# A change to a kernel

A Trainium2 kernel in raw Bass. Each change is traced through the code before it is run; then its result is given, and at the end why.

## The inputs

From the reference program:

~~~python
kernel_name = 'mk_xattn_ffn_d1_seqx_r2_7ed6f2'
~~~

The reference program's inputs, by name, type and shape:

~~~text
x: float32 [16, 224, 512]
ctx_1024: float32 [16, 750, 512]
L0_xattn_Wq: float32 [512, 512]
L0_xattn_Wk: float32 [512, 512]
L0_xattn_Wv: float32 [512, 512]
L0_xattn_Wo: float32 [512, 512]
L0_ffn_W_sw: float32 [512, 8]
L0_ffn_b_sw: float32 [8]
L0_ffn_W1: float32 [8, 512, 2048]
L0_ffn_b1: float32 [8, 2048]
L0_ffn_W2: float32 [8, 2048, 512]
L0_ffn_b2: float32 [8, 512]
~~~

## The kernel

This version passes the check below. Parts that the changes do not touch are left out, as marked.

~~~python
from contextlib import ExitStack
import concourse.bass as bass
from concourse import mybir
ALU = mybir.AluOpType
ACT = mybir.ActivationFunctionType
AX_X = mybir.AxisListType.X
F32 = mybir.dt.float32
F32R = mybir.dt.float32r
BF16 = mybir.dt.bfloat16
I32 = mybir.dt.int32
U32 = mybir.dt.uint32
P = 128
EPS = 1e-5
STRETCH = 2.0 ** 0.5 / 1.41421
NOWHERE = 65536.0
C_ID, C_LOW, C_ONE, C_BASE, C_RANK, C_TOK, C_END = 0, 128, 240, 352, 368, 384, 386
def wait_alone(eng, sem, count, settled):
    if not isinstance(count, int):
        count = eng.compute_val(count)
        eng.wait_ge(settled, 1)
    eng.wait_ge(sem, count)
def later(eng, sem, count):
    if not (isinstance(count, int) and count <= 0):
        eng.wait_ge(sem, count)
MID_LINKS = 30
class Links:
    def __init__(self, eng, sem):
        self.eng, self.sem, self.base, self.n = eng, sem, 0, 0
    def __call__(self, instruction):
        instruction.then_inc(self.sem, 1)
        self.n += 1
    def count(self):
        return self.base + self.n
    def done(self):
        self.eng.wait_ge(self.sem, self.count())
class Shapes:
    def __init__(self, x, ctx_t, w1, w2):
        self.B, self.L, self.D = x.shape
        self.S = ctx_t.shape[3]
        self.H, self.HD = 16, 32
        self.E, self.CH = w1.shape[0], w1.shape[1]
# ... lines 42 to 44 left out
        self.CAP = self.T // self.E
        self.TP = 112
        self.NT = self.L // self.TP
        self.KC = self.D // P
        self.SP = 125
        self.NS = self.S // self.SP
        self.G = self.H // 4
        self.HALF = self.S // 2
def whole(nc, sh, x, ctx_t, wk_t, wv_t, wq_t, wo_t, w_sw, b_sw, w1, w2, b1, b2, consts, table, xrows, loads, out):
    B, L, D, S, KC, G, NS, TP, NT = sh.B, sh.L, sh.D, sh.S, sh.KC, sh.G, sh.NS, sh.TP, sh.NT
    SP, HALF, HD, E, CAP, T = sh.SP, sh.HALF, sh.HD, sh.E, sh.CAP, sh.T
    NI = G * NS
    SCALE = float(HD) ** -0.5
    KQ = 12 * 16
    PV, PB = 3, 5
    CH, FC = sh.CH, sh.FC
    NST = CAP // TP
    NF = FC // P
    FT = CH * NF
    with ExitStack() as ctx:
        def sb(name, shape, dt=F32):
            return ctx.enter_context(nc.sbuf_tensor(name, shape, dt))
        def sem(name):
            return ctx.enter_context(nc.semaphore(name))
        ps_s = ctx.enter_context(nc.psum_tensor("ps_scores", [P, 2, 2, 512], F32))
        ps_h = ctx.enter_context(nc.psum_tensor("ps_four", [P, 4, 512], F32))
        ps_o, ps_a, ps_b, ps_c = (ps_h[:, n, :] for n in range(4))
        ps_y = ps_s[:].rearrange("p a b n -> p (a b) n")
# ... lines 73 to 76 left out
        low16 = sb("low16", [TP, TP], BF16)
# ... lines 78 to 102 left out
        hot = sb("hot", [TP, NT, E])
        hot16 = sb("hot16", [TP, NT, E], BF16)
        sgp = sb("sgp", [TP, NT, E])
        sgn = sb("sgn", [TP, NT, E])
# ... lines 107 to 113 left out
        blank = sb("blank", [P, T // P], I32)
        b1_sb = sb("b1_sb", [P, E, FT])
        b1s = sb("b1s", [P, E, FT])
        gelu_first = sb("gelu_first", [TP, NT])
        tok = sb("tok", [TP, NST], I32)
        tok_next = sb("tok_next", [TP, NST], I32)
        def over(stack, name, shape, dt=F32):
            return stack.enter_context(nc.sbuf_tensor(name, shape, dt))
        def gap(stack, name, size):
            over(stack, name, [P, size])
        with ExitStack() as past:
            w_hl = {n: over(past, f"w{n}_hl", [P, 2, KC, D], F32R) for n in "qvk"}
            w_hl["o"] = wo_hl
            ctx_hl = over(past, "ctx_hl", [P, 2, KC, S], F32R)
            v_sb = over(past, "v_sb", [P, NS, D])
            kq_hl = over(past, "kq_hl", [P, 2, 2, 4 * L], F32R)
            q_st = over(past, "q_st", [P, 4, G, L], F32R)
            k_st = over(past, "k_st", [P, 2, 4, S], F32R)
            probs = over(past, "probs", [P, PB, 4, L])
        w1_raw = over(ctx, "w1_raw", [P, 4, KC, FC])
        w2_raw = over(ctx, "w2_raw", [P, 4, NF, D])
        w1_hl = over(ctx, "w1_hl", [P, 2, 2, KC, FC], F32R)
        w2_hl = over(ctx, "w2_hl", [P, 2, 2, NF, D], F32R)
        y_side = over(ctx, "y_side", [P, KC, CAP])
        gap(ctx, "gap_ctx", 2 * KC * S - 4 * NF * D - KC * CAP)
        xs_in = over(ctx, "xs_in", [TP, NST, D])
        hid = over(ctx, "hid", [P, 2, CAP])
        gap(ctx, "gap_v", NS * D - NST * D - 2 * CAP)
        hid_hl = over(ctx, "hid_hl", [P, 4, 2, CAP], F32R)
        xs_hl = over(ctx, "xs_hl", [P, 2, KC, CAP], F32R)
        res = over(ctx, "res", [TP, NST, D])
        res_b = over(ctx, "res_b", [TP, NST, D])
        b2_sb = over(ctx, "b2_sb", [TP, 1, D])
        gap(ctx, "gap_k", 8 * S - (2 * NST + 1) * D)
        y_sb = over(ctx, "y_sb", [TP, NST, D])
        cst_in, router_in = sem("cst_in"), sem("router_in")
        w_in = [sem(f"w_in{i}") for i in range(10)]
        raw_in = [sem(f"raw_in{k}") for k in range(4)]
        x_in_s = sem("x_in_s")
        xres_in = sem("xres_in")
        kst_in = [sem("kst_in0"), sem("kst_in1")]
        qst_in = sem("qst_in")
        xrows_kept, out_kept, numbered = sem("xrows_kept"), sem("out_kept"), sem("numbered")
        k_proj, v_proj, q_proj = sem("k_proj"), sem("v_proj"), sem("q_proj")
        xn_turned, wo_out, x2_turned = sem("xn_turned"), sem("wo_out"), sem("x2_turned")
        logits_out, pos_out = sem("logits_out"), sem("pos_out")
        scores_out, pv_out = sem("scores_out"), sem("pv_out")
        w_hi, w_lo = sem("w_hi"), sem("w_lo")
        ctx_hi, ctx_lo, first_hi = sem("ctx_hi"), sem("ctx_lo"), sem("first_hi")
        k_hi, k_lo, q_hi, q_lo = sem("k_hi"), sem("k_lo"), sem("q_hi"), sem("q_lo")
        xnt_hi, xnt_lo, o_hi, o_lo = sem("xnt_hi"), sem("xnt_lo"), sem("o_hi"), sem("o_lo")
# ... lines 165 to 169 left out
        counts_read = sem("counts_read")
        blank_set = sem("blank_set")
        var1_ready, var2_ready = sem("var1_ready"), sem("var2_ready")
        rstd1_ready, rstd2_ready = sem("rstd1_ready"), sem("rstd2_ready")
        xn_ready, x2_ready, xn2_ready = sem("xn_ready"), sem("x2_ready"), sem("xn2_ready")
        z_ready, hot_ready, rows_ready = sem("z_ready"), sem("hot_ready"), sem("rows_ready")
        rows_scaled, placed = sem("rows_scaled"), sem("placed")
        dve_link, pool_link = sem("dve_link"), sem("pool_link")
        xs_in_s, res_in, b2_in = sem("xs_in_s"), sem("res_in"), sem("b2_in")
        tok_in, tok_kept, blanked = sem("tok_in"), sem("tok_kept"), sem("blanked")
        b1_in = sem("b1_in")
        w1_in = [sem(f"w1_in{i}") for i in range(4)]
        w2_in = [sem(f"w2_in{i}") for i in range(4)]
        stored = sem("stored")
        b1_scaled = sem("b1_scaled")
        xs_turned, xs_hi, xs_lo = sem("xs_turned"), sem("xs_hi"), sem("xs_lo")
        w1_hi, w1_lo, w2_hi, w2_lo = sem("w1_hi"), sem("w1_lo"), sem("w2_hi"), sem("w2_lo")
        h_out, gelu_done, h_hi, h_lo = sem("h_out"), sem("gelu_done"), sem("h_hi"), sem("h_lo")
        y_chunk, y_ready = sem("y_chunk"), sem("y_ready")
        y_kept, y_turned = sem("y_kept"), sem("y_turned")
        res_ready = sem("res_ready")
        ident = cst[0:TP, C_ID:C_ID + TP]
        three = ((0, 0), (0, 1), (1, 0))
        def as_weights(t, dims):
            return t.rearrange(f"p {dims} -> p ({dims})")[:, 0:KC * D].rearrange("p (c d) -> p c d", d=D)
        HALVES = (slice(0, D // 2), slice(D // 2, D))
        ALL = slice(0, KC)
        as_halves = raw[:].rearrange("p a s -> p (a s)")[:, 0:KC * D // 2].rearrange("p (c d) -> p c d", d=D // 2)
        W_STEPS = tuple(("k", slice(k, k + 1), HALVES[0], v_sb[:, k:k + 1, HALVES[0]]) for k in range(KC))
        W_STEPS += tuple(("q", ALL, cols, as_weights(rows_all[:], "a b")[:, :, cols]) for cols in HALVES)
        W_STEPS += tuple(("v", slice(k, k + 2), slice(0, D), as_weights(probs[:], "a b c")[:, k:k + 2, :]) for k in (0, 2))
# ... lines 201 to 204 left out
        K_BUF, Q_BUF = (0, 0, 1, 0), 1
        def ctx_raw(k, first=False):
            if first and k >= 2:
                return aside[:, KC * D + (k - 2) * S:KC * D + (k - 1) * S]
            return raw[:, k, :] if k < 2 else (x_in_all, x_res_all)[k - 2][:].rearrange("p i d -> p (i d)")[:, 0:S]
        def k_bank(b, g, h):
            if isinstance(b, int) and b == 0 and g == 1:
                return (ps_c, ps_o)[h]
            return ((ps_a, ps_b), (ps_b, ps_c), (ps_b, ps_a), (ps_c, ps_a))[g][h]
        def o_out(g):
            return ps_o if g < G - 1 else ps_c
        def v_bank(b, t):
            if isinstance(b, int) and b == 0:
                return (ps_a, ps_b, ps_c)[t % 3]
            return (ps_b, ps_c, ps_a, ps_a, ps_b, ps_c)[t]
        turn_bank, q_bank = (ps_b, ps_c), (ps_a, ps_b)
        first_turn = (ps_s[:, 0, 0, :], ps_s[:, 1, 0, :])
        x2_bank = (ps_a, ps_c)
        o_bank = (ps_c, ps_a)
        def hold(eng, s, count):
            wait_alone(eng, s, count, mhalf_set)
        def after(eng, s, count):
            if not (isinstance(count, int) and count <= 0):
                hold(eng, s, count)
        def x_rows(b):
            return x[b].rearrange("(i p) d -> p i d", p=TP)
        def slot_tokens(e):
            return table.rearrange("(e i p) o -> e p (i o)", e=E, p=TP)[e]
        block = ctx.enter_context(nc.Block())
        @block.sync
        def _(sp):
            sources = {"k": wk_t, "q": wq_t, "v": wv_t, "o": wo_t}
            def load_weights(n):
                name, chunks, cols, place = W_STEPS[n]
                sp.dma_start(place, sources[name][:, chunks, cols]).then_inc(w_in[n], 16)
            for k in range(KC):
                load_weights(W_K + k)
                sp.dma_start(ctx_raw(k, True), ctx_t[0, k]).then_inc(raw_in[k], 16)
                if k == 2:
                    sp.dma_start(x_in, x_rows(0)).then_inc(x_in_s, 16)
# ... lines 245 to 251 left out
            def stack_k(b, g):
                hold(sp, k_hi, 8 * b + 2 * g + 2)
                after(sp, scores_out, NI * b + NS * (g - 1))
                for s, part in enumerate((0, 0, 1)):
                    if part == 1:
                        hold(sp, k_lo, 8 * b + 2 * g + 2)
                    for j in range(4):
                        sp.dma_start(k_st[32 * s:32 * s + 32, g % 2, j, :].bitcast(F32),
                                     kq_hl[32 * j:32 * j + 32, K_BUF[g], part, 0:S].bitcast(F32)).then_inc(kst_in[g % 2], 16)
            def stack_q(b):
                hold(sp, q_lo, 2 * b + 2)
                after(sp, scores_out, NI * b)
                for j in range(4):
                    for s, part in enumerate((0, 1, 0)):
                        sp.dma_start(q_st[32 * s:32 * s + 32, j, :, :].rearrange("p g l -> p (g l)").bitcast(F32),
                                     kq_hl[32 * j:32 * j + 32, Q_BUF, part, :].bitcast(F32)).then_inc(qst_in, 16)
            def body(b, last=False, first=False):
                if first:
# ... lines 270 to 275 left out
                    hold(sp, w_lo, W_O)
                else:
                    stack_q(b)
                    stack_k(b, 0)
# ... lines 280 to 293 left out
                stack_k(b, 3)
                if not last:
                    hold(sp, xn_turned, 2 * b + 4)
                    sp.dma_start(ctx_raw(2), ctx_t[b + 1, 2]).then_inc(raw_in[2], 16)
                if not last:
                    hold(sp, ctx_lo, 4 * b + 8)
                sp.dma_start(x_res, x_rows(b)).then_inc(xres_in, 16)
            body(0, first=True)
            with sp.Fori(1, B - 1) as b:
                body(b)
            body(B - 1, last=True)
            def load_chunk(e, c):
                if not (isinstance(e, int) and e == 0 and c < 4):
                    hold(sp, w1_lo, CH * e + c - 3)
                    hold(sp, w2_lo, CH * e + c - 3)
                sp.dma_start(w1_raw[:, c % 4], w1[e, c]).then_inc(w1_in[c % 4], 16)
                sp.dma_start(w2_raw[:, c % 4], w2[e, c]).then_inc(w2_in[c % 4], 16)
            def load_tokens(e):
                after(sp, tok_kept, e)
                sp.dma_start(tok_next[:], slot_tokens(e), allow_slow_non_contiguous=True).then_inc(tok_in, 16)
            def load_bias(e):
                after(sp, res_ready, e)
                sp.dma_start(b2_sb[:, 0, :], b2[e].partition_broadcast(TP)).then_inc(b2_in, 16)
            hold(sp, q_proj, 2 * B)
            hold(sp, v_proj, NS * B)
            for c in range(4):
                load_chunk(0, c)
            sp.dma_start(b1_sb[:], b1).then_inc(b1_in, 16)
            hold(sp, scores_out, NI * B)
            load_bias(0)
            load_chunk(0, 4)
            hold(sp, numbered, 16 + 16 * NT * B)
            load_tokens(0)
            def expert(e, first=False, last=False):
                for c in range(5 if first else 4, CH):
                    load_chunk(e, c)
                    if c == 5 and not last:
                        load_tokens(e + 1)
                if not last:
                    for c in range(4):
                        load_chunk(e + 1, c)
                    load_bias(e + 1)
            expert(0, first=True)
            with sp.Fori(1, E - 1) as e:
                expert(e)
            expert(E - 1, last=True)
        @block.gpsimd
        def _(pool):
            link = Links(pool, pool_link)
            nc.gpsimd.memset(mhalf[:], -0.5).then_inc(mhalf_set, 1)
            def split_hi(b):
                first = isinstance(b, int) and b == 0
                for k in range(2 if first else 0, KC):
                    hold(pool, raw_in[k], 16 * (b + 1))
                    if k == 0:
                        after(pool, k_proj, 8 * b)
                    nc.gpsimd.tensor_copy(ctx_hl[:, 0, k, :], ctx_raw(k, first)).then_inc(ctx_hi, 2 if first else 1)
            def inverse_std(ready, done, mv, var, rstd, n):
                hold(pool, ready, n + 1)
                link(nc.gpsimd.tensor_scalar(var[:], mv[:, :, 1], EPS, None, ALU.add))
                hold(pool, pool_link, link.count())
                nc.gpsimd.tensor_tensor(rstd[:], var[:], mhalf[:], ALU.pow).then_inc(done, 1)
            def token_rows(r):
                return slice(r * L, (r + 1) * L) if isinstance(r, int) else bass.ds(r * L, L)
            def scatter(r):
                hold(pool, rows_scaled, NT * (r + 1))
# ... lines 360 to 375 left out
            def body(b, first=False, last=False):
                if not first:
                    inverse_std(var2_ready, rstd2_ready, mv2, var2, rstd2, b - 1)
                if not last:
                    inverse_std(var1_ready, rstd1_ready, mv1, var1, rstd1, b + 1)
                if not last:
                    split_hi(b + 1)
                if not first:
                    scatter(b - 1)
# ... lines 385 to 397 left out
            def gather(e, dst, src, index, done):
                for i in range(NST):
                    pool.indirect_dma_start(
                        out=dst[:, i, :], out_offset=None, in_=src,
                        in_offset=bass.IndirectOffsetOnAxis(ap=index[:, i:i + 1].bitcast(U32), axis=0),
                        bounds_check=T - 1, oob_is_err=False).then_inc(done, 16)
            def gather_slots(e):
                hold(pool, tok_in, 16 * (e + 1))
                after(pool, xs_turned, KC * e)
                gather(e, xs_in, xrows, tok_next, xs_in_s)
            def store(e):
                for i in range(NST):
                    hold(pool, y_ready, NST * (e + 1) + i + 1)
                    pool.indirect_dma_start(
                        out=out, out_offset=bass.IndirectOffsetOnAxis(ap=tok[:, i:i + 1].bitcast(U32), axis=0),
                        in_=y_sb[:, i, :], in_offset=None, bounds_check=T - 1, oob_is_err=False).then_inc(stored, 16)
            def expert(e, first=False, last=False):
                if not first:
                    store(e - 1)
                    hold(pool, stored, 16 * NST * e)
                hold(pool, xs_in_s, 16 * NST * (e + 1))
                nc.gpsimd.tensor_copy(tok[:], tok_next[:]).then_inc(tok_kept, 1)
                hold(pool, tok_kept, e + 1)
                gather(e, res, out, tok, res_in)
                if not last:
                    gather_slots(e + 1)
                hold(pool, res_in, 16 * NST * (e + 1))
                hold(pool, b2_in, 16 * (e + 1))
                nc.gpsimd.tensor_tensor(res_b[:], res[:], b2_sb[:, 0:1, :].broadcast_to([TP, NST, D]),
                                        ALU.add).then_inc(res_ready, 1)
# ... lines 428 to 438 left out
        def _(act):
            def weights(n):
                name, chunks, cols, place = W_STEPS[n]
                act.wait_ge(w_in[n], 16)
                nc.scalar.copy(w_hl[name][:, 0, chunks, cols], place).then_inc(w_hi, 1)
            act.wait_ge(mhalf_set, 1)
            nc.scalar.activation(sgp[:, :, 0], mhalf[:], ACT.Sigmoid)
            for n in range(W_K, W_K + KC):
                weights(n)
            def k_split(b, g, h):
                if h == 0:
                    if g == 0:
                        later(act, kst_in[1], KQ * 2 * b)
                    elif g == 1:
                        act.wait_ge(kst_in[0], KQ * (2 * b + 1))
                    elif g == 2:
                        act.wait_ge(qst_in, KQ * (b + 1))
                    else:
                        act.wait_ge(kst_in[1], KQ * (2 * b + 1))
                act.wait_ge(k_proj, 8 * b + 2 * g + h + 1)
                bank = k_bank(b, g, h)
                nc.scalar.copy(kq_hl[:, K_BUF[g], 0, h * HALF:(h + 1) * HALF], bank[:, h:h + HALF]).then_inc(k_hi, 1)
            def turned(b, i, source, done, sem_in):
                act.wait_ge(sem_in, 2 * b + i + 1)
                dst = tok_hl[:, 0, :, i * TP:(i + 1) * TP]
                nc.scalar.copy(dst, source[:, 0:KC * TP].rearrange("p (c t) -> p c t", t=TP)).then_inc(done, 1)
            def values(b, t):
                act.wait_ge(v_proj, NS * b + t + 1)
                nc.scalar.copy(v_sb[0:SP, t, :], v_bank(b, t)[0:SP, :]).then_inc(v_ready, 1)
            def queries(b, i):
                act.wait_ge(q_proj, 2 * b + i + 1)
                if i == 0 and not (isinstance(b, int) and b == 0):
                    act.wait_ge(kst_in[0], KQ * 2 * b)
                nc.scalar.activation(kq_hl[:, Q_BUF, 0, 2 * L * i:2 * L * (i + 1)], q_bank[i][:, 0:2 * L],
                                     ACT.Copy, scale=SCALE).then_inc(q_hi, 1)
            def sigmoid(b, i):
                act.wait_ge(scores_out, NI * b + i + 1)
                nc.scalar.activation(probs[0:SP, i % PB].rearrange("p (a h) l -> p a (h l)", a=2),
                                     ps_s[0:SP, i % 2, :, 0:2 * L], ACT.Sigmoid).then_inc(probs_ready, 1)
            def attended(b, g):
                act.wait_ge(pv_out, NI * b + NS * (g + 1))
                nc.scalar.copy(o_hl[:, 0, g, :], o_out(g)[:, 0:L]).then_inc(o_hi, 1)
            def router(r):
                act.wait_ge(z_ready, r + 1)
                nc.scalar.activation(sgp[:], zed[:], ACT.Sigmoid).then_inc(router_sig, 1)
                nc.scalar.activation(sgn[:], zed[:], ACT.Sigmoid, scale=-1.0).then_inc(router_sig, 1)
            def body(b, first=False, last=False):
                if first:
# ... lines 487 to 502 left out
                    for t in (2, 3, 4, 5):
                        values(b, t)
                else:
                    k_split(b, 0, 1)
                    for t in (0, 1, 2):
# ... lines 508 to 519 left out
                        turned(b - 1, i, x2_bank[i], x2t_hi, x2_turned)
                    if not first and i == 9:
                        router(b - 1)
                    if not last and i == 11:
                        turned(b + 1, 0, turn_bank[0], xnt_hi, xn_turned)
                        turned(b + 1, 1, turn_bank[1], xnt_hi, xn_turned)
                    if not last and i in (15, 20):
                        queries(b + 1, i // 20)
                if not last:
                    k_split(b + 1, 0, 0)
                attended(b, G - 1)
            def split_w1(e, c):
                act.wait_ge(w1_in[c % 4], 16 * (2 * e + c // 4 + 1))
                if not (isinstance(e, int) and e == 0 and c < 2):
                    act.wait_ge(h_out, FT * e + NF * (c - 1))
                nc.scalar.copy(w1_hl[:, c % 2, 0], w1_raw[:, c % 4]).then_inc(w1_hi, 1)
            def split_w2(e, c):
                act.wait_ge(w2_in[c % 4], 16 * (2 * e + c // 4 + 1))
                if not (isinstance(e, int) and e == 0 and c < 2):
                    act.wait_ge(y_chunk, CH * e + c - 1)
                nc.scalar.copy(w2_hl[:, c % 2, 0], w2_raw[:, c % 4]).then_inc(w2_hi, 1)
            def split_slots(e):
                for k in range(KC):
                    act.wait_ge(xs_turned, KC * e + k + 1)
                    nc.scalar.copy(xs_hl[:, 0, k, :], ps_h[:, k, 0:CAP]).then_inc(xs_hi, 1)
            def keep_outputs(e):
                act.wait_ge(y_chunk, CH * (e + 1))
                for k in range(KC):
                    if k == 0 and not (isinstance(e, int) and e == 0):
                        act.wait_ge(y_turned, e)
                    nc.scalar.copy(y_side[:, k, :], ps_y[:, k, 0:CAP]).then_inc(y_kept, 1)
            def gelu(e, f):
                act.wait_ge(h_out, FT * e + f + 1)
                if not (isinstance(e, int) and e == 0 and f < 2):
                    act.wait_ge(h_lo, FT * e + f - 1)
                nc.scalar.activation(hid[:, f % 2, :], ps_h[:, f % 4, 0:CAP], ACT.Gelu,
                                     bias=b1s[:, e, f:f + 1],
                                     scale=STRETCH).then_inc(gelu_done, 1)
            def expert(e, first=False, last=False):
                for c in range(CH):
                    if not (last and c == CH - 1) and not (first and c == 0):
                        split_w1(e + (c + 1) // CH, (c + 1) % CH)
                    if c == 0 and not first:
                        keep_outputs(e - 1)
                    for f in (NF * c, NF * c + 1):
                        gelu(e, f)
                    if c == CH - 1 and not last:
                        split_slots(e + 1)
                    if not (last and c == CH - 1) and not (first and c == 0):
                        split_w2(e + (c + 1) // CH, (c + 1) % CH)
            body(0, first=True)
            with act.Fori(1, B - 1) as b:
                body(b)
            body(B - 1, last=True)
            act.wait_ge(k_proj, 8 * B)
            act.wait_ge(v_proj, NS * B)
            for c in range(2):
                split_w1(0, c)
# ... lines 578 to 580 left out
            router(B - 1)
            act.wait_ge(b1_in, 16)
            nc.scalar.activation(b1s[:], b1_sb[:], ACT.Copy, scale=STRETCH).then_inc(b1_scaled, 1)
            act.wait_ge(b1_scaled, 1)
            nc.scalar.activation(gelu_first[:], mhalf[:], ACT.Gelu)
            split_slots(0)
            expert(0, first=True)
            with act.Fori(1, E - 1) as e:
                expert(e)
            expert(E - 1, last=True)
            keep_outputs(E - 1)
        @block.vector
        def _(dve):
            v = nc.vector
            link = Links(dve, dve_link)
            def less(dst, whole, hi, scale=None):
                if scale is None:
                    return v.tensor_tensor(dst, whole, hi.bitcast(F32), ALU.subtract)
                return v.scalar_tensor_tensor(out=dst, in0=whole, scalar=scale, in1=hi.bitcast(F32),
                                              op0=ALU.mult, op1=ALU.subtract)
            v.memset(cum[:], 0.0).then_inc(counts_read, 1)
            v.memset(blank[:], int(NOWHERE)).then_inc(blank_set, 1)
            def split_lo(b, chunks=range(KC)):
                for k in chunks:
                    dve.wait_ge(ctx_hi, 4 * b + k + 1)
                    less(ctx_hl[:, 1, k, :], ctx_raw(k), ctx_hl[:, 0, k, :]).then_inc(ctx_lo, 1)
            def norm_stats(src, st, mv, ready, waits=()):
                for s, c in waits:
                    later(dve, s, c)
                for i in range(NT):
                    link(v.bn_stats(st[:, i, :], src(i)))
                hold(dve, dve_link, link.count())
                for i in range(NT):
                    ins = v.bn_aggr(mv[:, i, :], st[:, i, :])
                    if i < NT - 1:
                        link(ins)
                    else:
                        ins.then_inc(ready, 1)
            def norm1_stats(b):
                norm_stats(lambda i: x_in[:, i, :], st1, mv1, var1_ready, ((x_in_s, 16 * (b + 1)),))
            def norm1(b):
                dve.wait_ge(rstd1_ready, b + 1)
                for i in range(NT):
                    v.tensor_scalar(x_in[:, i, :], x_in[:, i, :], mv1[:, i, 0:1], rstd1[:, i:i + 1],
                                    ALU.subtract, ALU.mult).then_inc(xn_ready, 1)
            def k_split(b, g, h):
                dve.wait_ge(k_hi, 8 * b + 2 * g + h + 1)
                cols = slice(h * HALF, (h + 1) * HALF)
                less(kq_hl[:, K_BUF[g], 1, cols], k_bank(b, g, h)[:, h:h + HALF],
                     kq_hl[:, K_BUF[g], 0, cols]).then_inc(k_lo, 1)
            def turned(b, i, source, ready, done):
                dve.wait_ge(ready, 2 * b + i + 1)
                cols = slice(i * TP, (i + 1) * TP)
                less(tok_hl[:, 1, :, cols], source[:, 0:KC * TP].rearrange("p (c t) -> p c t", t=TP),
                     tok_hl[:, 0, :, cols]).then_inc(done, 1)
            def queries(b, i):
                dve.wait_ge(q_hi, 2 * b + i + 1)
                cols = slice(2 * L * i, 2 * L * (i + 1))
                less(kq_hl[:, Q_BUF, 1, cols], q_bank[i][:, 0:2 * L], kq_hl[:, Q_BUF, 0, cols], SCALE).then_inc(q_lo, 1)
            def attended(b, g):
                dve.wait_ge(o_hi, G * b + g + 1)
                less(o_hl[:, 1, g, :], o_out(g)[:, 0:L], o_hl[:, 0, g, :]).then_inc(o_lo, 1)
            def residual(r, i, banks=o_bank):
                if i == 0:
                    dve.wait_ge(xres_in, 16 * (r + 1))
                dve.wait_ge(wo_out, 2 * r + i + 1)
                v.tensor_tensor(rows[:, i, D:2 * D], banks[i][0:TP, 0:D], x_res[:, i, :],
                                ALU.add).then_inc(x2_ready, 1)
            def norm2_stats(r):
                norm_stats(lambda i: rows[:, i, D:2 * D], st2, mv2, var2_ready, ((x2_ready, 2 * r + 2),))
            def norm2(r):
                dve.wait_ge(rstd2_ready, r + 1)
                later(dve, out_kept, 16 * r)
                later(dve, xrows_kept, 16 * r)
                for i in range(NT):
                    v.tensor_scalar(xn2[:, i, :], rows[:, i, D:2 * D], mv2[:, i, 0:1], rstd2[:, i:i + 1],
                                    ALU.subtract, ALU.mult).then_inc(xn2_ready, 1)
            def wide(t, n=E):
                return t[:, :, None].broadcast_to([TP, NT, n])
# ... lines 660 to 663 left out
            def choose(r, bank):
# ... lines 665 to 678 left out
                link.done()
                v.tensor_tensor(hot16[:], cand[:], wide(best), ALU.is_equal).then_inc(hot_ready, 1)
                link(v.tensor_tensor(hot[:], cand[:], wide(best), ALU.is_equal))
            def scale_tokens(r):
# ... lines 683 to 702 left out
            def final(i):
                return v.scalar_tensor_tensor(out=xn2[:, i, :], in0=rows[:, i, 0:D], scalar=dropped[:, i:i + 1],
                                              in1=rows[:, i, D:2 * D], op0=ALU.mult, op1=ALU.add)
# ... lines 706 to 731 left out
            def weights(n):
                name, chunks, cols, place = W_STEPS[n]
                dve.wait_ge(w_hi, n + 1)
                less(w_hl[name][:, 1, chunks, cols], place, w_hl[name][:, 0, chunks, cols]).then_inc(w_lo, 1)
            for k in range(KC):
                weights(W_K + k)
                if k < 2:
                    dve.wait_ge(raw_in[k], 16)
                    v.tensor_copy(ctx_hl[:, 0, k, :], ctx_raw(k, True)).then_inc(first_hi, 1)
                    dve.wait_ge(first_hi, k + 1)
                else:
                    dve.wait_ge(ctx_hi, 2 * (k - 1))
                less(ctx_hl[:, 1, k, :], ctx_raw(k, True), ctx_hl[:, 0, k, :]).then_inc(ctx_lo, 1)
            def last_tables():
                dve.wait_ge(cst_in, 16)
                dve.wait_ge(router_in, 32)
                v.memset(sw_hl[:].bitcast(I32), 0).then_inc(prep, 1)
                dve.wait_ge(prep, 1)
                v.tensor_copy(sw_hl[:, :, 0:E], sw_raw[:]).then_inc(prep, 1)
                dve.wait_ge(prep, 2)
                less(sw_hl[:, :, E:2 * E], sw_raw[:], sw_hl[:, :, 0:E]).then_inc(prep, 1)
                v.tensor_copy(low16[:], cst[0:TP, C_LOW:C_LOW + TP]).then_inc(prep, 1)
                v.tensor_copy(one16[:], cst[0:TP, C_ONE:C_ONE + TP]).then_inc(prep, 1)
            def body(b, first=False, last=False):
# ... lines 756 to 811 left out
                attended(b, 3)
            def split_w1(e, c):
                dve.wait_ge(w1_hi, CH * e + c + 1)
                less(w1_hl[:, c % 2, 1], w1_raw[:, c % 4], w1_hl[:, c % 2, 0]).then_inc(w1_lo, 1)
            def split_w2(e, c):
                dve.wait_ge(w2_hi, CH * e + c + 1)
                less(w2_hl[:, c % 2, 1], w2_raw[:, c % 4], w2_hl[:, c % 2, 0]).then_inc(w2_lo, 1)
            def split_slots(e):
                for k in range(KC):
                    dve.wait_ge(xs_hi, KC * e + k + 1)
                    less(xs_hl[:, 1, k, :], ps_h[:, k, 0:CAP], xs_hl[:, 0, k, :]).then_inc(xs_lo, 1)
            def split_hidden(e, f):
                dve.wait_ge(gelu_done, FT * e + f + 1)
                if not (isinstance(e, int) and e == 0 and f < 4):
                    dve.wait_ge(y_chunk, CH * e + f // 2 - 1)
                v.tensor_copy(hid_hl[:, f % 4, 0, :], hid[:, f % 2, :]).then_inc(h_hi, 1)
                dve.wait_ge(h_hi, FT * e + f + 1)
                less(hid_hl[:, f % 4, 1, :], hid[:, f % 2, :], hid_hl[:, f % 4, 0, :]).then_inc(h_lo, 1)
            def results(e):
                dve.wait_ge(y_chunk, CH * (e + 1))
                dve.wait_ge(y_kept, KC * (e + 1))
                dve.wait_ge(y_turned, e + 1)
                dve.wait_ge(res_ready, e + 1)
                for i in range(NST):
                    v.scalar_tensor_tensor(out=y_sb[:, i, :], in0=ps_y[0:TP, i, :], scalar=1.0 / STRETCH,
                                           in1=res_b[:, i, :], op0=ALU.mult, op1=ALU.add).then_inc(y_ready, 1)
            def expert(e, first=False, last=False):
                for c in range(CH):
                    if not (last and c == CH - 1) and not (first and c == 0):
                        split_w1(e + (c + 1) // CH, (c + 1) % CH)
                    for f in (NF * c, NF * c + 1):
                        split_hidden(e, f)
                    if c == 0 and not first:
                        results(e - 1)
                    if c == CH - 1 and not last:
                        split_slots(e + 1)
                    if not (last and c == CH - 1) and not (first and c == 0):
                        split_w2(e + (c + 1) // CH, (c + 1) % CH)
            body(0, first=True)
            start = link.n
            with dve.Fori(1, B - 1) as b:
# ... lines 853 to 855 left out
            link.base, link.n = start + MID_LINKS * (B - 2), 0
            body(B - 1, last=True)
            split_w1(0, 0)
            split_w2(0, 0)
# ... lines 860 to 872 left out
            dve.wait_ge(probs_ready, NI * B)
            for i in range(NST):
                v.memset(ps_y[:, i, :], 0.0).then_inc(y_ready, 1)
            split_slots(0)
            expert(0, first=True)
            with dve.Fori(1, E - 1) as e:
                expert(e)
# ... lines 880 to 882 left out
        def _(pe):
# ... lines 884 to 908 left out
            def project_v(b, t):
                for k in range(KC):
                    if isinstance(b, int) and b == 0 and t == 0:
                        pe.wait_ge(w_lo, W_V + k // 2 + 1)
                    for n, (a, c) in enumerate(three):
                        last = mm(v_bank(b, t)[0:SP, :], ctx_hl[:, a, k, t * SP:(t + 1) * SP], w_hl["v"][:, c, k, :],
                                  start=(k == 0 and n == 0), stop=(k == KC - 1 and n == 2))
                last.then_inc(v_proj, 1)
            def project_q(b, i, parts=(0, 1)):
                for part in parts:
                    g = 2 * i + part
                    for k in range(KC):
                        for n, (a, c) in enumerate(three):
                            last = mm(q_bank[i][:, part * L:(part + 1) * L], w_hl["q"][:, a, k, g * P:(g + 1) * P],
                                      tok_hl[:, c, k, :], start=(k == 0 and n == 0), stop=(k == KC - 1 and n == 2))
                if 1 in parts:
                    last.then_inc(q_proj, 1)
            def project_o(r, i, bank):
                for g in range(G):
                    for n, (a, c) in enumerate(three):
                        last = mm(bank[0:TP, :], o_hl[:, a, g, i * TP:(i + 1) * TP], w_hl["o"][:, c, g, :],
                                  start=(g == 0 and n == 0), stop=(g == G - 1 and n == 2))
                last.then_inc(wo_out, 1)
            def turn(src, i, bank, done):
                for k in range(KC):
                    last = nc.tensor.transpose(bank[:, k * TP:(k + 1) * TP], src[:, i, k * P:(k + 1) * P], ident)
                last.then_inc(done, 1)
# ... lines 936 to 947 left out
            def attend(b, i, last=False):
                g, t = divmod(i, NS)
                if i == 0:
                    pe.wait_ge(v_ready, NS * (b + 1))
                if t == 0:
                    if g < G - 1:
# ... lines 954 to 962 left out
            Q_AT = (14, 15, 17, 20)
            def route(r, bank):
                pe.wait_ge(x2t_lo, 2 * r + 2)
                for i in range(NT):
                    for k in range(KC):
                        for a in (0, 1):
                            last = mm(bank[0:TP, i * P:(i + 1) * P], tok_hl[:, a, k, i * TP:(i + 1) * TP],
                                      sw_hl[:, k, :], start=(k == 0 and a == 0), stop=(k == KC - 1 and a == 1))
                last.then_inc(logits_out, 1)
            def count(r, bank):
                pe.wait_ge(hot_ready, r + 1)
                bank = bank[:, 2 * L:512]
                mm(bank[0:TP, 0:E], low16[:], hot16[:, 0, :], start=True, stop=True)
                mm(bank[0:TP, E:2 * E], low16[:], hot16[:, 1, :], start=True, stop=False)
                mm(bank[0:TP, E:2 * E], one16[:], hot16[:, 0, :], start=False, stop=True)
                mm(bank[0:TP, 2 * E:3 * E], one16[:], hot16[:, 0, :], start=True, stop=False)
                mm(bank[0:TP, 2 * E:3 * E], one16[:], hot16[:, 1, :], start=False, stop=True).then_inc(pos_out, 1)
            def body(b, first=False, last=False):
                if first:
# ... lines 982 to 1002 left out
                else:
# ... lines 1004 to 1015 left out
                    project_v(b, 2)
                    pe.wait_ge(v_ready, NS * b + 1)
                    project_k(b, 1, 0)
                    pe.wait_ge(v_ready, NS * b + 2)
                    project_k(b, 1, 1)
                    pe.wait_ge(v_ready, NS * b + 3)
                    project_v(b, 3)
                    pe.wait_ge(k_lo, 8 * b + 3)
# ... lines 1024 to 1026 left out
                for i in range(NI):
                    scores(b, i)
                    if not first:
                        if i == 0:
                            pe.wait_ge(v_ready, NS * b + 4)
                            pe.wait_ge(xn2_ready, 2 * b - 1)
                            turn(xn2, 0, x2_bank[0], x2_turned)
                            pe.wait_ge(v_ready, NS * b + 5)
                        if i == 1:
                            pe.wait_ge(v_ready, NS * b + 6)
                            pe.wait_ge(xn2_ready, 2 * b)
                            turn(xn2, 1, x2_bank[1], x2_turned)
# ... lines 1039 to 1078 left out
                for n in range(NI - PV, NI):
                    attend(b, n)
            body(0, first=True)
            pe.wait_ge(w_lo, W_O + 1)
            pe.wait_ge(prep, 5)
            with pe.Fori(1, B - 1) as b:
                body(b)
            body(B - 1, last=True)
            r = B - 1
            pe.wait_ge(k_lo, 8 * B)
            pe.wait_ge(o_lo, G * B)
            project_o(r, 0, ps_b)
            project_o(r, 1, ps_a)
            pe.wait_ge(xn2_ready, 2 * r + 1)
            turn(xn2, 0, ps_c, x2_turned)
            pe.wait_ge(xn2_ready, 2 * r + 2)
            turn(xn2, 1, ps_b, x2_turned)
            route(r, ps_a)
            count(r, ps_c)
            def turn_slots(e):
                pe.wait_ge(xs_in_s, 16 * NST * (e + 1))
                for k in range(KC):
                    if not (isinstance(e, int) and e == 0):
                        pe.wait_ge(gelu_done, FT * e - KC + k + 1)
                    for i in range(NST):
                        last = nc.tensor.transpose(ps_h[:, k, i * TP:(i + 1) * TP], xs_in[:, i, k * P:(k + 1) * P], ident)
                    last.then_inc(xs_turned, 1)
            def hidden(e, c, tiles=NST, later=0):
                n_slots = tiles * TP
                pe.wait_ge(w1_lo, CH * e + c + 1 + later)
                for m in range(NF):
                    f = NF * c + m
                    if c < 2:
                        pe.wait_ge(xs_lo, KC * (e + 1))
                    else:
                        pe.wait_ge(gelu_done, FT * e + f - 3 + NF * later)
                    for k in range(KC):
                        for n, (a, d) in enumerate(three):
                            last = mm(ps_h[:, f % 4, 0:n_slots], w1_hl[:, c % 2, a, k, m * P:(m + 1) * P],
                                      xs_hl[:, d, k, 0:n_slots], start=(k == 0 and n == 0), stop=(k == KC - 1 and n == 2))
                    last.then_inc(h_out, 1)
            def outputs(e, c, tiles, parts=range(NF), later=0):
                if 0 in parts:
                    pe.wait_ge(w2_lo, CH * e + c + 1 + later)
                for m in parts:
                    f = NF * c + m
                    pe.wait_ge(h_lo, FT * e + f + 1 + NF * later)
                    for i in range(1 if tiles == 1 else KC):
                        if f == 0:
                            pe.wait_ge(y_ready, NST * e + i + 1)
                        for n, (a, d) in enumerate(three):
                            if tiles == 1:
                                out_rows, left, right = ps_y[0:TP, 0, :], hid_hl[:, f % 4, a, 0:TP], w2_hl[:, c % 2, d, m, :]
                            else:
                                out_rows = ps_y[:, i, 0:tiles * TP]
                                left = w2_hl[:, c % 2, d, m, i * P:(i + 1) * P]
                                right = hid_hl[:, f % 4, a, 0:tiles * TP]
                            last = mm(out_rows, left, right, start=(f == 0 and n == 0), stop=(f == FT - 1 and n == 2),
                                      skip_group_check=True)
                            if tiles == 1 and f == FT - 1 and n == 1:
                                last.then_inc(y_turned, 1)
                if NF - 1 in parts:
                    last.then_inc(y_chunk, 1)
            def turn_outputs(e, tiles):
                pe.wait_ge(y_kept, KC * (e + 1))
                for i in range(tiles):
                    for k in range(KC):
                        last = nc.tensor.transpose(ps_y[0:TP, i, k * P:(k + 1) * P], y_side[:, k, i * TP:(i + 1) * TP],
                                                   cst[:, C_ID:C_ID + P])
                last.then_inc(y_turned, 1)
            def arm(e, tiles, last):
                for c in range(2):
                    hidden(e, c + 1, tiles)
                    outputs(e, c, tiles)
                with pe.Fori(0, (CH - 4) // 2) as p:
                    for c in range(2, 4):
                        hidden(e, c + 1, tiles, 2 * p)
                        outputs(e, c, tiles, later=2 * p)
                hidden(e, CH - 1, tiles)
                outputs(e, CH - 2, tiles, (0,))
                if not last:
                    turn_slots(e + 1)
                outputs(e, CH - 2, tiles, (1,))
                outputs(e, CH - 1, tiles)
                if not last:
                    hidden(e + 1, 0)
                if tiles > 1:
                    turn_outputs(e, tiles)
            def expert(e, last=False):
                load = pe.value_load(loads[0:1, bass.ds(e, 1)])
                with pe.If(load <= TP):
                    arm(e, 1, last)
                with pe.Else():
                    with pe.If(load <= 3 * TP):
                        arm(e, 3, last)
                    with pe.Else():
                        arm(e, NST, last)
            turn_slots(0)
            hidden(0, 0)
            pe.wait_ge(loads_ready, 1)
            with pe.Fori(0, E - 1) as e:
                expert(e)
            expert(E - 1, last=True)
def cross_attention_experts(nc, x, ctx_t, wq_t, wk_t, wv_t, wo_t, w_sw, b_sw, w1, b1, w2, b2, consts, out):
    sh = Shapes(x, ctx_t, w1, w2)
    table = nc.dram_tensor("table", (sh.T, 1), I32, kind="Internal").ap()
    xrows = nc.dram_tensor("xrows", (sh.T, sh.D), F32, kind="Internal").ap()
    out_rows = out.rearrange("b l d -> (b l) d")
    with nc.sbuf_tensor("loads", [1, sh.E], I32) as loads:
        whole(nc, sh, x, ctx_t, wk_t, wv_t, wq_t, wo_t, w_sw, b_sw, w1, w2, b1, b2, consts, table, xrows, loads, out_rows)
def _constants(tokens_per_tile, experts, capacity):
    import numpy as np
    tp = tokens_per_tile
    c = np.zeros((P, C_END), np.float32)
    c[:, C_ID:C_ID + P] = np.eye(P)
    c[:tp, C_LOW:C_LOW + tp] = np.triu(np.ones((tp, tp)), 1)
    c[:tp, C_ONE:C_ONE + tp] = 1
    c[:, C_BASE:C_BASE + 2 * experts] = np.tile(np.arange(experts) * capacity, 2)
    c[:, C_RANK:C_RANK + 2 * experts] = np.tile(experts - np.arange(experts), 2)
    c[:, C_TOK] = np.arange(P)
    c[:, C_TOK + 1] = np.arange(P) + tp
    return c
def kernel(x, ctx_1024, L0_xattn_Wq, L0_xattn_Wk, L0_xattn_Wv, L0_xattn_Wo, L0_ffn_W_sw, L0_ffn_b_sw,
           L0_ffn_W1, L0_ffn_b1, L0_ffn_W2, L0_ffn_b2):
# ... lines 1203 to 1205 left out
    B, L, D = x.shape
    S = ctx_1024.shape[1]
    E, _, F = L0_ffn_W1.shape
    KC, CH = D // P, F // 256
    def columns(w):
        return np.asarray(w).T.reshape(KC, P, -1).transpose(1, 0, 2)
    arrays = {
        "x": np.asarray(x),
# ... lines 1214 to 1226 left out
    ins = {n: nc.dram_tensor(n, a.shape, mybir.dt.from_np(a.dtype), kind="ExternalInput").ap() for n, a in arrays.items()}
    out = nc.dram_tensor("out", (B, L, D), F32, kind="ExternalOutput").ap()
# ... lines 1229 to 1232 left out
~~~

## The check

Each version is built for the chip and then run in the instruction-level simulator with its race detector on. The run must end, and the outputs must be finite and agree with the reference within bounds. A version can fail by a data race, a semaphore race, a deadlock, NaN or inf, wrong values, a read of memory that it has not written, or a refusal by the build. The simulator fills memory that was never written with NaN and refuses most reads of bytes that still belong to an earlier tile. The race detector takes semaphore waits and drains, with what follows from them, as order. Queue order serves between TensorE's matmuls and transposes, except in the row-tile case below; on another engine it does not order a compute instruction's write after an earlier compute instruction's read, whatever the distance. It also counts as data races, when nothing orders them, two engines on one PSUM bank and 32-partition quadrant, reads included; two matmuls from different row tiles of one tiling mode into one bank and quadrant; and two Pool instructions in which different Q7 cores both read or both write the same 16 partitions, the cores being counted from each operand's start partition. A wait on an engine's compute instruction covers its earlier compute instructions. Most reads of SBUF or PSUM bytes last written under another tensor's name are refused, padding included.

## Change 1, to the kernel above

~~~diff
--- before.py
+++ after.py
@@ -137,15 +137,16 @@
         y_side = over(ctx, "y_side", [P, KC, CAP])
         gap(ctx, "gap_ctx", 2 * KC * S - 4 * NF * D - KC * CAP)
         xs_in = over(ctx, "xs_in", [TP, NST, D])
-        hid = over(ctx, "hid", [P, 2, CAP])
-        gap(ctx, "gap_v", NS * D - NST * D - 2 * CAP)
+        gap(ctx, "gap_v", NS * D - NST * D)
         hid_hl = over(ctx, "hid_hl", [P, 4, 2, CAP], F32R)
         xs_hl = over(ctx, "xs_hl", [P, 2, KC, CAP], F32R)
         res = over(ctx, "res", [TP, NST, D])
         res_b = over(ctx, "res_b", [TP, NST, D])
         b2_sb = over(ctx, "b2_sb", [TP, 1, D])
-        gap(ctx, "gap_k", 8 * S - (2 * NST + 1) * D)
+        xs_one = over(ctx, "xs_one", [P, KC, TP])
+        gap(ctx, "gap_k", 8 * S - (2 * NST + 1) * D - KC * TP)
         y_sb = over(ctx, "y_sb", [TP, NST, D])
+        hid = over(ctx, "hid", [P, 4, CAP])
         cst_in, router_in = sem("cst_in"), sem("router_in")
         w_in = [sem(f"w_in{i}") for i in range(10)]
         raw_in = [sem(f"raw_in{k}") for k in range(4)]
@@ -182,7 +183,7 @@
         w2_in = [sem(f"w2_in{i}") for i in range(4)]
         stored = sem("stored")
         b1_scaled = sem("b1_scaled")
-        xs_turned, xs_hi, xs_lo = sem("xs_turned"), sem("xs_hi"), sem("xs_lo")
+        xs_turned, xs_hi, xs_lo, xs_kept = sem("xs_turned"), sem("xs_hi"), sem("xs_lo"), sem("xs_kept")
         w1_hi, w1_lo, w2_hi, w2_lo = sem("w1_hi"), sem("w1_lo"), sem("w2_hi"), sem("w2_lo")
         h_out, gelu_done, h_hi, h_lo = sem("h_out"), sem("gelu_done"), sem("h_hi"), sem("h_lo")
         y_chunk, y_ready = sem("y_chunk"), sem("y_ready")
@@ -306,6 +307,7 @@
                 if not (isinstance(e, int) and e == 0 and c < 4):
                     hold(sp, w1_lo, CH * e + c - 3)
                     hold(sp, w2_lo, CH * e + c - 3)
+                    hold(sp, y_chunk, CH * e + c - 3)
                 sp.dma_start(w1_raw[:, c % 4], w1[e, c]).then_inc(w1_in[c % 4], 16)
                 sp.dma_start(w2_raw[:, c % 4], w2[e, c]).then_inc(w2_in[c % 4], 16)
             def load_tokens(e):
@@ -321,9 +323,9 @@
             sp.dma_start(b1_sb[:], b1).then_inc(b1_in, 16)
             hold(sp, scores_out, NI * B)
             load_bias(0)
-            load_chunk(0, 4)
             hold(sp, numbered, 16 + 16 * NT * B)
             load_tokens(0)
+            load_chunk(0, 4)
             def expert(e, first=False, last=False):
                 for c in range(5 if first else 4, CH):
                     load_chunk(e, c)
@@ -532,15 +534,18 @@
                 act.wait_ge(w1_in[c % 4], 16 * (2 * e + c // 4 + 1))
                 if not (isinstance(e, int) and e == 0 and c < 2):
                     act.wait_ge(h_out, FT * e + NF * (c - 1))
+                    act.wait_ge(w1_lo, CH * e + c - 1)
                 nc.scalar.copy(w1_hl[:, c % 2, 0], w1_raw[:, c % 4]).then_inc(w1_hi, 1)
             def split_w2(e, c):
                 act.wait_ge(w2_in[c % 4], 16 * (2 * e + c // 4 + 1))
                 if not (isinstance(e, int) and e == 0 and c < 2):
                     act.wait_ge(y_chunk, CH * e + c - 1)
+                    act.wait_ge(w2_lo, CH * e + c - 1)
                 nc.scalar.copy(w2_hl[:, c % 2, 0], w2_raw[:, c % 4]).then_inc(w2_hi, 1)
             def split_slots(e):
                 for k in range(KC):
                     act.wait_ge(xs_turned, KC * e + k + 1)
+                    nc.scalar.copy(xs_one[:, k, :], ps_h[:, k, 0:TP]).then_inc(xs_kept, 1)
                     nc.scalar.copy(xs_hl[:, 0, k, :], ps_h[:, k, 0:CAP]).then_inc(xs_hi, 1)
             def keep_outputs(e):
                 act.wait_ge(y_chunk, CH * (e + 1))
@@ -550,9 +555,10 @@
                     nc.scalar.copy(y_side[:, k, :], ps_y[:, k, 0:CAP]).then_inc(y_kept, 1)
             def gelu(e, f):
                 act.wait_ge(h_out, FT * e + f + 1)
-                if not (isinstance(e, int) and e == 0 and f < 2):
-                    act.wait_ge(h_lo, FT * e + f - 1)
-                nc.scalar.activation(hid[:, f % 2, :], ps_h[:, f % 4, 0:CAP], ACT.Gelu,
+                if not (isinstance(e, int) and e == 0 and f < 4):
+                    act.wait_ge(h_lo, FT * e + f - 3)
+                    act.wait_ge(y_chunk, CH * e + f // 2 - 1)
+                nc.scalar.activation(hid[:, f % 4, :], ps_h[:, f % 4, 0:CAP], ACT.Gelu,
                                      bias=b1s[:, e, f:f + 1],
                                      scale=STRETCH).then_inc(gelu_done, 1)
             def expert(e, first=False, last=False):
@@ -824,9 +830,9 @@
                 dve.wait_ge(gelu_done, FT * e + f + 1)
                 if not (isinstance(e, int) and e == 0 and f < 4):
                     dve.wait_ge(y_chunk, CH * e + f // 2 - 1)
-                v.tensor_copy(hid_hl[:, f % 4, 0, :], hid[:, f % 2, :]).then_inc(h_hi, 1)
+                v.tensor_copy(hid_hl[:, f % 4, 0, :], hid[:, f % 4, :]).then_inc(h_hi, 1)
                 dve.wait_ge(h_hi, FT * e + f + 1)
-                less(hid_hl[:, f % 4, 1, :], hid[:, f % 2, :], hid_hl[:, f % 4, 0, :]).then_inc(h_lo, 1)
+                less(hid_hl[:, f % 4, 1, :], hid[:, f % 4, :], hid_hl[:, f % 4, 0, :]).then_inc(h_lo, 1)
             def results(e):
                 dve.wait_ge(y_chunk, CH * (e + 1))
                 dve.wait_ge(y_kept, KC * (e + 1))
@@ -1103,6 +1109,35 @@
                     for i in range(NST):
                         last = nc.tensor.transpose(ps_h[:, k, i * TP:(i + 1) * TP], xs_in[:, i, k * P:(k + 1) * P], ident)
                     last.then_inc(xs_turned, 1)
+            def loaded(e, c, w_in, passed):
+                pe.wait_ge(w_in[c % 4], 16 * (2 * e + c // 4 + 1 + passed))
+            def hidden_whole(e, c, later=0, passed=0):
+                loaded(e, c, w1_in, passed)
+                pe.wait_ge(xs_kept, KC * (e + 1))
+                for m in range(NF):
+                    f = NF * c + m
+                    if c < 2:
+                        pe.wait_ge(xs_lo, KC * (e + 1))
+                    else:
+                        pe.wait_ge(gelu_done, FT * e + f - 3 + NF * later)
+                    for k in range(KC):
+                        last = mm(ps_h[:, f % 4, 0:TP], w1_raw[:, c % 4, k, m * P:(m + 1) * P], xs_one[:, k, :],
+                                  start=(k == 0), stop=(k == KC - 1))
+                    last.then_inc(h_out, 1)
+            def outputs_whole(e, c, parts=range(NF), later=0, passed=0):
+                if 0 in parts:
+                    loaded(e, c, w2_in, passed)
+                for m in parts:
+                    f = NF * c + m
+                    pe.wait_ge(gelu_done, FT * e + f + 1 + NF * later)
+                    if f == 0:
+                        pe.wait_ge(y_ready, NST * e + 1)
+                    if f == FT - 1:
+                        pe.wait_ge(y_kept, KC * e)
+                    last = mm(ps_y[0:TP, 0, :], hid[:, f % 4, 0:TP], w2_raw[:, c % 4, m, :],
+                              start=(f == 0), stop=(f == FT - 1), skip_group_check=True)
+                if NF - 1 in parts:
+                    last.then_inc(y_chunk, 1)
             def hidden(e, c, tiles=NST, later=0):
                 n_slots = tiles * TP
                 pe.wait_ge(w1_lo, CH * e + c + 1 + later)
@@ -1141,11 +1176,27 @@
                     last.then_inc(y_chunk, 1)
             def turn_outputs(e, tiles):
                 pe.wait_ge(y_kept, KC * (e + 1))
+                if tiles == 1:
+                    mm(ps_y[0:TP, 1, 0:E], low16[:], hot16[:, 0, :], start=True, stop=True,
+                       skip_group_check=True).then_inc(y_turned, 1)
+                    return
                 for i in range(tiles):
                     for k in range(KC):
                         last = nc.tensor.transpose(ps_y[0:TP, i, k * P:(k + 1) * P], y_side[:, k, i * TP:(i + 1) * TP],
                                                    cst[:, C_ID:C_ID + P])
                 last.then_inc(y_turned, 1)
+            def arm_one(e, last):
+                hidden_whole(e, 1)
+                outputs_whole(e, 0)
+                for c in range(1, CH - 1):
+                    hidden_whole(e, c + 1)
+                    outputs_whole(e, c)
+                if not last:
+                    turn_slots(e + 1)
+                outputs_whole(e, CH - 1)
+                if not last:
+                    hidden(e + 1, 0)
+                turn_outputs(e, 1)
             def arm(e, tiles, last):
                 for c in range(2):
                     hidden(e, c + 1, tiles)
@@ -1167,7 +1218,7 @@
             def expert(e, last=False):
                 load = pe.value_load(loads[0:1, bass.ds(e, 1)])
                 with pe.If(load <= TP):
-                    arm(e, 1, last)
+                    arm_one(e, last)
                 with pe.Else():
                     with pe.If(load <= 3 * TP):
                         arm(e, 3, last)
~~~

### Trace

1. The hunks in order.
 - Buffers: `hid` moves from the old `v_sb` area to after `y_sb` and grows to 4 slots. `xs_one` is new, and `gap_v` and `gap_k` change.
 - Semaphore: `xs_kept` is new.
 - SP: `load_chunk` also holds on `y_chunk`, and `load_chunk(0, 4)` moves after `load_tokens(0)`.
 - ACT: `split_w1` and `split_w2` gain `w1_lo`/`w2_lo` waits. `split_slots` writes `xs_one`. `gelu` writes `hid[:, f % 4]` and waits on `h_lo` and `y_chunk`.
 - DVE: `split_hidden` reads `hid[:, f % 4]`.
 - PE: `loaded`, `hidden_whole`, `outputs_whole` and `arm_one` are new. `turn_outputs` with one tile issues a dummy matmul into `ps_y` bank 1. `expert` calls `arm_one` when `load <= TP`.

2. Sizes. The bank views and constants give D=512, KC=4, TP=112, E=8 (C_RANK − C_BASE = 16 = 2E), S=750, L=224, CAP=448 (NST=4), FC=256 and NF=2. The count `2*e + c//4 + 1` gives CH=8, so FT=16.

3. Does the layout still line up?
 - The `v_sb` area has 3072 words: 2048 for `xs_in` plus a gap of 1024.
 - The `k_st` area has 6000: 2048 + 2048 + 512 + 448 + a gap of 944.
 - `probs` has 5*4*224 = 4480: `y_sb` 2048 plus `hid` 1792 makes 3840, so the peak does not grow.

4. Can the new `hid` or `xs_one` collide with the earlier phase? `xs_one` lies on `k_st`, last read by score matmuls. ACT writes it after `xs_turned`, a later PE instruction, and PE order covers the scores. `hid` lies on `probs`; the first gelu waits for `h_out`, which comes after all attention matmuls on PE. Both tensors are written whole over 128 partitions before any read under their own names. Columns TP:CAP of `ps_h` in `gelu` are older written values, so they are finite.

5. Legality. `hidden_whole` multiplies F32 `w1_raw` [128,128] by F32 `xs_one` [128,112]. `outputs_whole` uses `hid` [128,112] and `w2_raw` [128,512], giving 512 fp32 columns, exactly one bank; the Trainium skill's PSUM page allows no more. Both operands of each matmul have one dtype. The `mm` helper is not printed, so its body is not judged. The dummy is bf16 on both sides, into [112, 8].

6. Can a load overwrite raw weights that PE is reading? Chunk j reuses slot j%4 after `hold(sp, y_chunk, CH * e + c - 3)`. For e=0, c=4 the count is 1, so outputs 0 is done, and PE issued hidden 0 before it. For e=1, c=0 the count is 5, so chunk 4 is finished. For c=3 the count is 8, so chunk 7 is finished. ACT and DVE reads are covered by `w1_lo` and `w2_lo`. PE's wait on `w1_in[c % 4]` cannot be met by a later load, because that load follows the same chunk's `y_chunk`.

7. Does the new SP hold make a cycle? At the start, `load_chunk(0, 4)` needs outputs 0, which need slots, which need `load_tokens(0)`; that is now ahead of it, as is `load_bias(0)`. In expert e, `load_tokens(e + 1)` follows chunk 5, which needs `y_chunk` 8e+2. Outputs e,0 need `y_ready` from results e−1, needing `res_ready` e and `b2_in` 16e, issued by the earlier `load_bias(e - 1)`. `turn_slots(e + 1)` needs those tokens, already reachable. Chunk (e+1,3) holds 8(e+1), needing outputs e,7, which depend on nothing later in the SP queue. No cycle appears.

8. `hid` reuse. `gelu` f writes slot f%4 after `h_lo` ≥ 16e+f−3, so DVE's read of f−4 is over, and after `y_chunk` ≥ 8e+f//2−1. At f=4 that is 8e+1: outputs 0, the readers of slots 0 and 1, are done. At e≥1, f=0 it is 8e−1 (chunk 6, slots 0,1); at f=2 it is 8e (chunk 7, slots 2,3). PE issues outputs c−2 before hidden c, so gelu never waits for work behind its own input. At f=15, the need is 8e+6, reached before `turn_slots` waits for `gelu_done` 16(e+1).

9. PSUM banks of `ps_h`. `hidden_whole` at c=1 waits for `xs_lo`, so both ACT and DVE slot reads have ended. From c=2, `gelu_done` ≥ 16e+f−3 covers the earlier reader of bank f%4; c=7 gives 16e+12 for f=15. `xs_one` for e+1 is rewritten only after `xs_turned`, later on PE than every `hidden_whole(e, ...)`. `xs_kept` cannot be overshot for that same reason.

10. `arm_one` no longer waits on `h_lo` or `w2_lo`. Does an order vanish with them? The dummy writes bank 1, read by DVE in results e−1 and by ACT in `keep_outputs(e)`. It waits for `y_kept` ≥ 4(e+1). Before that ACT ran gelu e,15, which waited for `h_lo` ≥ 16e+12; DVE runs results e−1 before split f=2, so its reads are finished. The same chain orders the bank 1–3 memsets before ACT's first `keep_outputs(0)`. Bank 0 is protected by `y_ready` ≥ 4e+1.

11. `y_turned` counts. Each expert adds one: the dummy in `arm_one`, or the last transpose in the other arms. Results e wait for e+1. Does `turn_outputs` hang? ACT reaches `keep_outputs(e)` after `split_w1(e + 1, 1)`, needing `h_out` 16(e+1), `w1_lo` 8(e+1) and chunk (e+1,1), held only to `y_chunk` 8e+6. All are reached before the dummy. For the last expert, ACT calls `keep_outputs(E - 1)`. `hidden(e + 1, 0)` before the dummy needs `xs_lo` and `w1_lo`, both earlier in ACT's and DVE's order than `keep_outputs` and results.

12. New waits in the splits: chunk c reuses slot c%2 after `w1_lo` ≥ 8e+c−1, so DVE finished chunk c−2. DVE processes that before needing chunk c. The w2 form matches. `wait_ge(y_kept, KC * e)` at e=0 asks for 0, already true.

13. Values. `start=(f == 0)` with flags clear thereafter sums 16 products in bank 0, and no other group starts in that bank meanwhile. The dummy starts only bank 1, whose rows belong to slots beyond a load of at most 112. Their token numbers should be out of bounds and dropped by `bounds_check`; `place_tokens` is not printed. Banks 1–3 hold finite leftovers. The whole fp32 product replaces three split products, so accuracy does not drop.

14. Weighing. No fault stands. The riskiest new access is the dummy's write of `ps_y` bank 1, closed by `pe.wait_ge(y_kept, KC * (e + 1))` together with gelu's `h_lo` wait. The raw-weight reads are closed by `hold(sp, y_chunk, CH * e + c - 3)`. The forecast is a pass, with residual doubt on the build of the unrolled branch.

Verdict before the run: it passes the check (chance of passing: 83 in 100).

### Result

The version passed the check. It also gave the right result on a Trainium2 chip.

## Why change 1 passed

A near version failed with a data race:

~~~text
RaceCondition: Single-core race (core 0)
WRITE(w1_hl) without proper synchronization with prior op READ(w1_hl) which is DVE instruction #1141, but this WRITE is only synchronized with DVE instructions through #1140.
Prior Instruction I-2540 : DVE TensorTensor wait:S[w1_hi]>=3 out=[dt.float32r@w1_hl_set+1024:[[4096, 128], [1, 1024]]] in=[dt.float32@w1_raw_set+2048:[[4096, 128], [1, 1024]], dt.float32@w1_hl_set:[[4096, 128], [1, 1024]]] op=AluOpType.subtract  update:S[w1_lo]++1
Current Instruction I-1476 : ACT TensorCopy wait:S[h_out]>=6 out=[dt.float32r@w1_hl_set:[[4096, 128], [1, 1024]]] in=[dt.float32@w1_raw_set:[[4096, 128], [1, 1024]]]  update:S[w1_hi]++1
~~~

From that version to this one:

~~~diff
--- before.py
+++ after.py
@@ -535,4 +535,5 @@
                 if not (isinstance(e, int) and e == 0 and c < 2):
                     act.wait_ge(h_out, FT * e + NF * (c - 1))
+                    act.wait_ge(w1_lo, CH * e + c - 1)
                 nc.scalar.copy(w1_hl[:, c % 2, 0], w1_raw[:, c % 4]).then_inc(w1_hi, 1)
             def split_w2(e, c):
@@ -540,4 +541,5 @@
                 if not (isinstance(e, int) and e == 0 and c < 2):
                     act.wait_ge(y_chunk, CH * e + c - 1)
+                    act.wait_ge(w2_lo, CH * e + c - 1)
                 nc.scalar.copy(w2_hl[:, c % 2, 0], w2_raw[:, c % 4]).then_inc(w2_hi, 1)
             def split_slots(e):
~~~

The easiest break is the reuse of `w1_hl` slot `c % 2`. In the earlier kernel PE's `hidden` waited on `w1_lo` before its `h_out` increment, so ACT's `h_out` wait in `split_w1` also covered DVE's residue pass. `hidden_whole` waits on `w1_in` and reads `w1_raw`, so its `h_out` carries no such order. The added `act.wait_ge(w1_lo, CH * e + c - 1)` restores it.

The near version lacks that line. Its ACT copy with `S[h_out]>=6` is e=0, c=4, since NF*(c-1)=6, and writes slot 0. The prior I-2540 waits `w1_hi>=3` and reads `w1_raw_set+2048`: it is chunk 2, also slot 0. Order reached only DVE #1140, likely the subtraction of `split_hidden(0, 1)`, through gelu f=5's `h_lo` ≥ 2. With the new line ACT waits for `w1_lo` ≥ 3, which is chunk 2's subtraction.

`act.wait_ge(w2_lo, CH * e + c - 1)` does the same for `w2_hl`, because `outputs_whole` no longer waits on `w2_lo`; a version without that line alone is not run.

The rule is the message's: a write needs a wait that follows the other engine's read. The Trainium skill likewise says that engines meet only through semaphores. The near version's chip behaviour is not run.

The trace in hindsight. The forecast was right. Step 12 decided it: `w1_lo` ≥ 8e+c−1 means that chunk c−2 is finished; for e=0, c=4 that is 3, which covers I-2540. It did not say why the line had become necessary, namely that `h_out` no longer follows `w1_lo`. Step 10 asked what order vanishes with the dropped waits but tested only `ps_y`, and step 14 ranked the dummy write as riskiest, a place that the near run does not concern. 

Step 5 left the unprinted `mm` open, and step 13 rested on the unprinted `place_tokens`. The result settles these for the check, along with step 14's doubt about building the unrolled branch; the right output on the chip supports the values too.

To carry over. When a new path on one engine drops a wait but still increments the same progress semaphore, list the other engines whose buffer reuse relied on that semaphore to imply the dropped wait, and check that each is still ordered, by a direct wait or through a chain of waits.
